# A change to a kernel

A Trainium2 kernel in raw Bass. Each change is traced through the code before it is run; then its result is given, and at the end why.

## The inputs

The reference program's inputs, by name, type and shape:

~~~text
x: float32 [1024, 512]
src: int32 [16384]
dst: int32 [16384]
L0_gnn_Wq: float32 [512, 512]
L0_gnn_bq: float32 [512]
L0_gnn_Wk: float32 [512, 512]
L0_gnn_bk: float32 [512]
L0_gnn_Wv: float32 [512, 512]
L0_gnn_bv: float32 [512]
L0_mix_W_in: float32 [512, 512]
L0_mix_b_in: float32 [512]
L0_mix_W_q: float32 [64, 4]
L0_mix_W_k: float32 [64, 4]
L0_mix_W_v: float32 [64, 64]
L0_mix_W_out: float32 [512, 512]
L0_mix_b_out: float32 [512]
L0_ffn_weight: float32 [512, 512]
L0_ffn_bias: float32 [512]
L1_gnn_Wq: float32 [2, 512, 512]
L1_gnn_bq: float32 [2, 512]
L1_gnn_Wk: float32 [2, 512, 512]
L1_gnn_Wv: float32 [2, 512, 512]
L1_gnn_Wo: float32 [2, 512, 512]
L1_gnn_bo: float32 [2, 512]
L1_gnn_W1: float32 [2, 256, 512]
L1_gnn_b1: float32 [2, 256]
L1_gnn_W2: float32 [2, 512, 256]
L1_gnn_b2: float32 [2, 512]
L1_gnn_g1: float32 [2, 512]
L1_gnn_beta1: float32 [2, 512]
L1_gnn_g2: float32 [2, 512]
L1_gnn_beta2: float32 [2, 512]
L1_gnn_ln_g: float32 [512]
L1_gnn_ln_b: float32 [512]
L1_mix_Wqkv: float32 [512, 1536]
L1_mix_Wout: float32 [512, 512]
L1_mix_bout: float32 [512]
L1_ffn_and_w1: float32 [160, 160]
L1_ffn_and_b1: float32 [160]
L1_ffn_and_w2: float32 [160, 160]
L1_ffn_and_b2: float32 [160]
L1_ffn_or_w1: float32 [160, 160]
L1_ffn_or_b1: float32 [160]
L1_ffn_or_w2: float32 [160, 160]
L1_ffn_or_b2: float32 [160]
L1_ffn_xor_w1: float32 [160, 160]
L1_ffn_xor_b1: float32 [160]
L1_ffn_xor_w2: float32 [160, 160]
L1_ffn_xor_b2: float32 [160]
~~~

## The kernel

This version passes the check below. Parts that the changes do not touch are left out, as marked.

~~~python
import numpy as np
import concourse.bass as bass
from concourse import mybir
from contextlib import ExitStack
N = 1024
D = 512
E = 16384
P = 128
TT = N // P
FC = D // P
EC = E // P
H = 8
# ... lines 13 to 26 left out
UNITS = H * TT
# ... lines 28 to 32 left out
FLIPS = [n for n in range(UNITS - 8) if n % 2 == 1]
FLIP_BUFFERS = 2
FLIPS_BEFORE = {n: i for i, n in enumerate(FLIPS)}
def attention_order():
    order = [("q", 0), ("q", 1), ("k", 0), ("k", 1)]
    for n in range(0, UNITS + LAG + 4, 2):
        m = n - LAG
        if 0 <= m < UNITS:
            order += [("flip" if i in FLIPS_BEFORE else "turn", i) for i in (m, m + 1)]
# ... lines 42 to 158 left out
def build(nc, a, out):
    fp32, fp32r, bf16, fp16, i32 = mybir.dt.float32, mybir.dt.float32r, mybir.dt.bfloat16, mybir.dt.float16, mybir.dt.int32
# ... lines 161 to 164 left out
    with ctx:
        def sb(name, shape, dt=fp32):
            return ctx.enter_context(nc.sbuf_tensor(name, shape, dt))
        def sem(name):
            return ctx.enter_context(nc.semaphore(name))
# ... lines 170 to 174 left out
        XT = sb("XT", [P, FC, N])
        qs_at = nc.sbuf_base
        QZ = sb("QZ", [P, 2, 2, N])
        QS = nc.alloc_sbuf_tensor_at("QS", [P, 2, 2, D], fp32r, offset=qs_at)
        ks_at = nc.sbuf_base
        KR = sb("KR", [P, 2, N])
        KS0 = nc.alloc_sbuf_tensor_at("KS0", [P, 2, N], fp32r, offset=ks_at)
        ag_at = nc.sbuf_base
        AG = sb("AG", [P, FC, N])
        mask_at = nc.sbuf_base
        MASK = sb("MASK", [P, TT, N])
        pt_at = nc.sbuf_base
        PT = sb("PT", [P, 12288])
        KS = [KS0, nc.alloc_sbuf_tensor_at("KS1", [P, 2, N], fp32r, offset=pt_at + 4 * 10240)]
        sm_at = nc.sbuf_base
        SM = sb("SM", [P, 2, N])
# ... lines 191 to 207 left out
        FL = sb("FL", [P, FLIP_BUFFERS, N])
        psum = ctx.enter_context(nc.psum_tensor("slots", [P, 4, N], fp32))
# ... lines 210 to 234 left out
        X0R, X0L = split_at("X0R", xt_at, [P, FC, N]), split_at("X0L", ag_at, [P, FC, N])
        Q0R, Q0L = split_at("Q0R", w_at + 4 * FC * D, [P, FC, N]), split_at("Q0L", qs_at, [P, FC, N])
        V0R, V0L = split_at("V0R", xn_at, [P, TT, D]), split_at("V0L", pt_at, [P, TT, D])
        P0R, P0L = ([split_at(f"P0{c}{n}", at + 4 * N * r, [P, TT, P]) for n, at in enumerate((pt_at + 4 * 10240, w_at + 4 * 2 * FC * D))]
# ... lines 239 to 247 left out
        def split_part(name, shape):
            n = shape[1] * shape[2]
            o[0] += n
            return split_at(name, mask_at + 4 * (5 * N + o[0] - n), shape)
# ... lines 252 to 267 left out
        ucol, wcol, crow = rl[:, 8:12], bns[:, 0:4], bns[:]
        xshift = nm[:]
        XN1 = PT[:, 4096:8192].rearrange("p (t d) -> p t d", t=TT)
        K1 = PT[:, 0:4096].rearrange("p (t d) -> p t d", t=TT)
        V1 = PT[:, 4096:8256].rearrange("p (t c n) -> p t c n", t=TT, c=FC)
        kvT1 = PT[:, 8256:8768].rearrange("p (c n) -> p c n", c=FC)
        kvm = PT[:, 9216:9728].rearrange("p (c n) -> p c n", c=FC)
        key_sums = PT[:, 11392:11520].rearrange("p (c e) -> p c e", c=FC)
        z1 = PT[:, 11520:11584].rearrange("p (t c e) -> p t c e", t=TT, c=FC)
        zx = PT[:, 4096:8192].rearrange("p (c t e n) -> p c t e n", c=FC, t=TT, e=2)
        blk = PT[:, 11264:11392]
        XTR, XTL = split_at("XTR", ag_at, [P, FC, N]), split_at("XTL", xt_at, [P, FC, N])
        WL = [split_at(f"WL{s}", w_at + 4 * FC * D * s, [P, FC, D]) for s in range(WSLOTS)]
        WKR = split_at("WKR", ks_at, [P, FC, D])
        QLOW, QHIGH = split_at("QLOW", qs_at, [P, FC, D]), split_at("QHIGH", qs_at + 4 * FC * D, [P, FC, D])
        v1_whole = QZ[:, 0].rearrange("p b n -> p (b n)").rearrange("p (k n) -> p k n", k=FC)
        W2R = split_at("W2R", w_at + 4 * FC * D * 2, [P, FC, D])
        ROUNDED = {"k1": WKR, "v1": QHIGH, "q1": WKR, "gv0": QHIGH}
        REST = {"v1": QLOW, **{name: WL[WSLOT[name]] for name in ("k1", "q1", "gv0")}}
        for l in range(L):
            ROUNDED.update({f"gq{l}": W2R, f"gk{l}": QHIGH, f"go{l}": W2R})
            REST.update({f"g{k}{l}": WL[WSLOT[f"g{k}{l}"]] for k in "qko"})
        M1R, M1L = QLOW, split_at("M1L", pt_at + 4 * 9216, [P, FC, D])
        SXR, AGR, AGL = split_at("SXR", x_at, [P, FC, N]), split_at("AGR", x_at, [P, FC, N]), split_at("AGL", ag_at, [P, FC, N])
        gv1_whole = PT[:, 0:FC * D].rearrange("p (k n) -> p k n", k=FC)
        Q1R, Q1L = split_at("Q1R", pt_at + 4 * 4096, [P, FC, N]), split_at("Q1L", pt_at, [P, FC, N])
        QT1 = PT[:, 0:4096].rearrange("p (c n) -> p c n", c=FC)
        PTr = PT[:, 0:8192].rearrange("p (b e u s q) -> p b e u s q", b=2, e=2, u=8, s=TT)
        SMs = [SM[:, 0, :], SM[:, 1, :], PT[:, 8192:9216], PT[:, 9216:10240]]
        GV = XN
        rT = nc.alloc_sbuf_tensor_at("rT", [64, P], fp32r, offset=ones_at)
        sel = nc.alloc_sbuf_tensor_at("sel", [64, TT, P], fp32r, offset=bc_at)
        HT = PT[:, 0:HG * 2 * N].rearrange("p (g n) -> p g n", g=HG)
        W1s = qz[:, 0:3 * GE]
        w2m = qz[:, 1504:1632].rearrange("p (g k) -> p g k", g=HG)
        YS = SM[:].rearrange("p a b -> p (a b)")
        b2bc = qz[:, 992:995]
        F6 = qz[:, 1024:1120].rearrange("p (t r j) -> p t r j", t=TT, r=2)
        Fr = nc.alloc_sbuf_tensor_at("Fr", [P, 2 * TT, P], fp32r, offset=pt_at + 4 * 8192)
        FT = nc.alloc_sbuf_tensor_at("FT", [P, 2 * N], fp32r, offset=qs_at + 4 * 2048)
        W1r = nc.alloc_sbuf_tensor_at("W1r", [P, 3 * GE], fp32r, offset=qs_at + 4 * 512)
        bits = ag[:, 0:512].rearrange("p (t j n) -> p t j n", t=TT, j=4)
        m16 = ag[:, 512:544].rearrange("p (t j) -> p t j", t=TT)
        i16 = ag[:, 544:560]
        i16m = ag[:, 560:576]
        flags = ag[:, 576:608].rearrange("p (t j) -> p t j", t=TT)
        ysel = ag[:, 608:656].rearrange("p (t r k) -> p t r k", t=TT, r=2)
        pick = ag[:, 656:680].rearrange("p (t k) -> p t k", t=TT)
        res = ag[:, 688:704].rearrange("p (t r) -> p t r", t=TT)
        act_on = ag[:, 704:712]
        oneh = ag[:, 768:1024].rearrange("p (t r n) -> p t r n", t=TT, r=2)
        sumc = ag[:, 1024:1040].rearrange("p (c t) -> p c t", c=2)
        gsum, g_neg, gsq = (ag[:, 1080 + 2 * n:1082 + 2 * n] for n in range(3))
        parking = [ag[:, at:at + D] for at in (1100, 2112, 3584)]
        ysum, neg_mean, ysq = (ag[:, 1040 + 8 * n:1048 + 8 * n] for n in range(3))
        squares = ag[:, 3072:3584]
        half_up, inv_std = ag[:, 1064:1072], ag[:, 1072:1080]
        yk = ag[:, 2048:2096].rearrange("p (t r k) -> p t r k", t=TT, r=2)
        psum_full, dve_evacuated, act_evacuated, xT_evacuated = (
            sem(n) for n in ("psum_full", "dve_evacuated", "act_evacuated", "xT_evacuated"))
        w_loaded = [sem(f"w_loaded{s}") for s in range(WSLOTS)]
        row_loaded = [sem(f"row_loaded{s}") for s in range(2)]
        x_loaded = [sem(f"x_loaded{j}") for j in range(4)]
        idx_loaded, cols_loaded, bd_loaded, nib_loaded, v1_loaded = (
            sem(n) for n in ("idx_loaded", "cols_loaded", "bd_loaded", "nib_loaded", "v1_loaded"))
        const_made, bd_cleared, blk_made, i16_made = (
            sem(n) for n in ("const_made", "bd_cleared", "blk_made", "i16_made"))
        pool_link, dve_link = sem("pool_link"), sem("dve_link")
        bounds_made, onehot_ready, onehot_used, mm_bounds = (
            sem(n) for n in ("bounds_made", "onehot_ready", "onehot_used", "minmax_made"))
        sums_made, bnd_made = sem("prefix_sums_made"), sem("bnd_made")
        state_moved, state_rounded, state_rest, state_whole, x_back, gv1_loaded = (
# ... lines 340 to 346 stand in the diff
        v_loaded, mixrows_loaded, ones_row_made, x_var, x_std, x_shift_made = (
            sem(n) for n in ("v_loaded", "mixrows_loaded", "ones_row_made", "x_var", "x_std", "x_shift_made"))
        wq_rounded, m_rounded, m0_split, wv_rounded, wv_split, x0_rounded, keys_normed = (
            sem(n) for n in ("wq_rounded", "m_rounded", "m0_split", "wv_rounded", "wv_split", "x0_rounded", "keys_normed"))
        counts_floored, logs_taken, mask_made = sem("counts_floored"), sem("logs_taken"), sem("mask_made")
        negm_made, masked0, probs0 = sem("negm_made"), sem("masked0"), sem("probs0")
        rows_normed, var_ready, std_ready = sem("rows_normed"), sem("var_ready"), sem("std_ready")
        keys_max_ready, keys_exp, queries_shifted, queries_exp, queries_normed = (
            sem(n) for n in ("keys_max_ready", "keys_exp", "queries_shifted", "queries_exp", "queries_normed"))
        x2_var, x2_std, x2_shift_made = (sem(n) for n in ("x2_var", "x2_std", "x2_shift_made"))
        wstat, wsign, wmean, ffn_row = sem("w_sums"), sem("w_signs"), sem("w_mean"), sem("ffn_row_used")
        kneg, kexp, x1_biased = sem("min_ready"), sem("elu_exp"), sem("x1_biased")
        probs, recips, bn_ready, state_ready, act_chunk_ready = (
            sem(n) for n in ("probs", "recips", "bn_ready", "state_ready", "act_chunk_ready"))
        q_rounded, q_split, k_rounded, sel_made = (sem(n) for n in ("q_rounded", "q_split", "k_rounded", "sel_made"))
        v0_rounded, q0_rounded, p0_rounded = (sem(n) for n in ("v0_rounded", "q0_rounded", "p0_rounded"))
        xT_rounded, w_rounded, w_split, x_spilled, ffn_made, ffn_added, z_inverted, z_spread_act, z_spread_dve = (
            sem(n) for n in ("xT_rounded", "w_rounded", "w_split", "x_spilled", "ffn_made", "ffn_added", "z_inverted", "z_spread_act", "z_spread_dve"))
        m1_rounded, q1_scaled_rounded, q1_scaled_split = (
            sem(n) for n in ("m1_rounded", "q1_scaled_rounded", "q1_scaled_split"))
        hid_ready, stored = sem("features_ready"), sem("stored")
        y_summed, mean_taken, y_squared = sem("y_summed"), sem("mean_taken"), sem("y_squared")
        g_summed, g_mean_taken, g_squared = sem("g_summed"), sem("g_mean_taken"), sem("g_squared")
        shift_added, out_summed, nibbles_added, hid_cleared, w1_split, sum_ready = (
            sem(n) for n in ("shift_added", "out_summed", "nibbles_added", "hid_cleared", "w1_split", "sum_coefficients_ready"))
        slot_of = lambda name, i: psum[:, INDEX[(name, i)] % 4, :]
        def evacuated(name, i):
            engine = JOBS[INDEX[(name, i)]][1]
            return {"dve": dve_evacuated, "act": act_evacuated, "dve_xT": xT_evacuated}[engine], EVAC_COUNT[(name, i)]
        def own_p0(i):
            return 1 if i in (5, 7) else 0
        def full(eng, name, i):
            eng.wait_ge(psum_full, INDEX[(name, i)] + 1)
            return slot_of(name, i)
        def done(eng, name, i):
            eng.wait_ge(*evacuated(name, i))
        def col(name, c=None):
            at, w = COLS[name]
            return cols[:, at:at + w] if c is None else cols[:, at + c:at + c + 1]
        def wtile(name):
            return W[:, WSLOT[name], :].rearrange("p (k n) -> p k n", k=FC)
        def split_source(eng, name):
            if name == "v1":
                eng.wait_ge(v1_loaded, 16)
                return v1_whole
            w_ready(eng, name)
            return wtile(name)
        def w_ready(eng, name):
            eng.wait_ge(w_loaded[WSLOT[name]], 16 * W_ROUND[name])
        def row(name):
            return BC[:, ROWS.index(name) % 2, :]
        def row_ready(eng, name):
            n = ROWS.index(name)
            eng.wait_ge(row_loaded[n % 2], 16 * (n // 2 + 1))
        def pt_free(eng, l, n):
            g = n // 4
            if g >= 2:
                eng.wait_ge(psum_full, INDEX[(f"agg{l}g", g - 2)] + 1)
            else:
# ... lines 406 to 412 stand in the diff
            half = n // 2 % 2 * 4
            copy_out(PTr[:, g % 2, n % 2, half:half + 4, :, :].rearrange("p b s q -> p s b q"), f"turn{l}g", n,
                     lambda s: s.rearrange("p (s b q) -> p s b q", s=TT, b=4))
        LAST_USE = {
            "wqT": ("M", 1), "wkT": ("score0", TT - 1), "winT": ("attn0", TT - 1), "win": ("xmT", 0),
            "wout": ("mixM", 0), "ffn": ("ffn", 3), "k1": ("k1", 3), "q1": ("q1", 3),
            "wout1": ("mixout1", 3)}
        for l in range(L):
            LAST_USE.update({"gv0": ("gv0", 3), f"gq{l}": (f"q{l}g", H - 1), f"gk{l}": (f"k{l}g", H - 1),
                             f"go{l}": (f"wo{l}", 3), f"w12{l}": (f"f{l}", 3)})
        block = ctx.enter_context(nc.Block())
        @block.sync
        def _(sp):
            sp.dma_start(idx_i, a["idx"]).then_inc(idx_loaded, 16)
            def load_row(n):
                sp.dma_start(BC[:, n % 2, :], a["rows"][n:n + 1, :].broadcast_to([P, D])).then_inc(row_loaded[n % 2], 16)
            def load_weight(name):
                s = WSLOT[name]
                if W_BEFORE[name]:
                    sp.wait_ge(psum_full, INDEX[LAST_USE[W_BEFORE[name]]] + 1)
                if name.startswith("w12"):
                    l = int(name[-1])
                    sp.dma_start(W[:, s, :], a["w12"][l]).then_inc(w_loaded[s], 16)
                else:
                    sp.dma_start(wtile(name), a[name].rearrange("(k p) n -> p k n", p=P)).then_inc(w_loaded[s], 16)
            for name in ("wqT", "wkT"):
                load_weight(name)
            x_v = a["x"].rearrange("(t p) d -> p t d", p=P)
            for j in range(4):
                sp.dma_start(X[:, 2 * j:2 * j + 2, :], x_v[:, 2 * j:2 * j + 2, :]).then_inc(x_loaded[j], 16)
            load_weight("winT")
            sp.dma_start(bias_rows, a["brows"].unsqueeze(0).broadcast_to([P, 2, D])).then_inc(bias_rows_loaded, 16)
            sp.dma_start(wqn, a["wq"].rearrange("(c p) n -> p c n", p=P)).then_inc(wqn_loaded, 16)
            sp.dma_start(cols[:], a["cols"]).then_inc(cols_loaded, 16)
            sp.dma_start(wkn, a["wk"].rearrange("(c p) n -> p c n", p=P)).then_inc(wkn_loaded, 16)
            sp.dma_start(wv0, a["v0"].rearrange("(k p) n -> p k n", p=P)).then_inc(v_loaded, 16)
            sp.dma_start(QF[32:34, :], a["mixrows"]).then_inc(mixrows_loaded, 16)
            for name, _ in WEIGHTS[3:6]:
                load_weight(name)
            sp.wait_ge(psum_full, INDEX[("mixout", 3)] + 1)
            load_row(0)
            load_row(1)
            load_weight("k1")
            sp.dma_start(v1_whole, a["v1"].rearrange("(k p) n -> p k n", p=P)).then_inc(v1_loaded, 16)
            for name in ("q1", "wout1", "gv0", "gq0", "gk0"):
                load_weight(name)
            spill_v = a["spill"].rearrange("p (t d) -> p t d", t=TT)
            for j in range(4):
                done(sp, "mixout1", j)
# ... lines 462 to 480 stand in the diff
                    sp.dma_start(gv1_whole, a["gv1"].rearrange("(k p) n -> p k n", p=P)).then_inc(gv1_loaded, 16)
# ... lines 482 to 492 stand in the diff
            sp.wait_ge(psum_full, INDEX[(f"wo{L - 1}", 3)] + 1)
            sp.dma_start(X[:], spill_v).then_inc(x_back, 16)
            sp.wait_ge(hid_cleared, 1)
            for at in range(0, P, 32):
                for r0, n, row0 in ((0, 2, 0), (44, 3, 2)):
                    sp.dma_start(W1s[at + row0:at + row0 + n, :].rearrange("r (k e) -> r k e", k=3),
                                 a["nw1"][:, r0:r0 + n, :].rearrange("k r e -> r k e")).then_inc(nib_loaded, 16)
                sp.dma_start(W1s[at + 5:at + 6, :], a["nb1"]).then_inc(nib_loaded, 16)
            for g in range(HG):
                for k in range(3):
                    h0, h1 = max(GU * g, GE * k), min(GU * (g + 1), GE * (k + 1))
                    if h0 < h1:
                        sp.dma_start(w2m[h0 - GU * g:h1 - GU * g, g, k:k + 1],
                                     a["nw2"][k:k + 1, h0 - GE * k:h1 - GE * k].rearrange("k e -> e k")).then_inc(nib_loaded, 16)
            sp.dma_start(b2bc, a["nb2"].broadcast_to([P, 3])).then_inc(nib_loaded, 16)
            sp.wait_ge(stored, 32)
        @block.gpsimd
        def _(pool):
            links = [0]
            def link(ins):
                links[0] += 1
                ins.then_inc(pool_link, 1)
                pool.wait_ge(pool_link, links[0])
            def head_mask(m):
                link(nc.gpsimd.memset(m, 1.0))
                m4 = m.rearrange("p c (h r) -> p c h r", r=R)
                link(nc.gpsimd.affine_select(out=m4, in_=m4, compare_op=ALU.is_ge, fill=0.0, base=0,
                                             pattern=[[P, FC], [-DH, H], [0, R]], channel_multiplier=1))
                return nc.gpsimd.affine_select(out=m4, in_=m4, compare_op=ALU.is_ge, fill=0.0, base=DH - 1,
                                               pattern=[[-P, FC], [DH, H], [0, R]], channel_multiplier=-1)
            nc.gpsimd.memset(bd_flat, 0.0)
            nc.gpsimd.memset(bdv, 0.0).then_inc(bd_cleared, 1)
            link(nc.gpsimd.memset(ident[:], 0.0))
            nc.gpsimd.affine_select(out=ident[:], in_=ident[:], compare_op=ALU.not_equal, fill=1.0, base=0,
                                    pattern=[[-1, P]], channel_multiplier=1).then_inc(const_made, 1)
            nc.gpsimd.iota(iota, [[1, N]], base=0, channel_multiplier=0,
                           allow_small_or_imprecise_dtypes=True).then_inc(const_made, 1)
            nc.gpsimd.iota(lo8, [[0, 1]], base=0, channel_multiplier=P,
                           allow_small_or_imprecise_dtypes=True).then_inc(const_made, 1)
            nc.gpsimd.iota(lo127, [[0, 1]], base=P - 1, channel_multiplier=P,
                           allow_small_or_imprecise_dtypes=True).then_inc(const_made, 1)
            nc.gpsimd.iota(c8, [[1, EC]], base=0, channel_multiplier=0,
                           allow_small_or_imprecise_dtypes=True).then_inc(const_made, 1)
            for m, fill, first_m in ((earlier, 1.0, -1), (upto, -1.0, 0)):
                link(nc.gpsimd.memset(m, fill))
                nc.gpsimd.affine_select(out=m, in_=m, compare_op=ALU.is_ge, fill=0.0, base=first_m,
                                        pattern=[[1, TT]], channel_multiplier=-1).then_inc(sums_made, 1)
            nc.gpsimd.memset(zeros, 0.0).then_inc(const_made, 1)
            pool.wait_ge(const_made, 6)
            nc.gpsimd.memset(qsT[32:34, :], 1.0).then_inc(ones_row_made, 1)
            pool.wait_ge(ones_row_made, 1)
            nc.gpsimd.memset(ones[:], 1.0).then_inc(const_made, 1)
            head_mask(hm).then_inc(const_made, 1)
            for i in range(TT + 2):
                if i < TT:
                    done(pool, "adjT", 6)
                    done(pool, "adjT", 7)
                    if i >= 2:
                        pool.wait_ge(masked0, i - 1)
                    nc.gpsimd.tensor_scalar(negm[:, i % 2, :], adj0[:, i, :], -NEG, NEG, ALU.mult, ALU.add).then_inc(negm_made, 1)
                if i >= 2:
                    pool.wait_ge(logs_taken, i - 1)
                    nc.gpsimd.tensor_tensor(MASK[:, i - 2, :], MASK[:, i - 2, :], KR[:, i % 2, :],
                                            ALU.add).then_inc(mask_made, 1)
                if i < TT:
                    if i >= 2:
                        pool.wait_ge(mask_made, i - 1)
                    nc.gpsimd.tensor_scalar(KR[:, i % 2, :], MASK[:, i, :], 1.0, None, ALU.max).then_inc(counts_floored, 1)
                    link(nc.gpsimd.tensor_scalar(MASK[:, i, :], MASK[:, i, :], 0.5, NO_EDGE, ALU.is_lt, ALU.mult))
            def add_ffn(j):
                xs = X[:, 2 * j:2 * j + 2, :]
                pool.wait_ge(ffn_made, j + 1)
# ... lines 565 to 640 left out
        def _(act):
# ... lines 642 to 669 left out
            for hf in range(2):
                half = slice(hf * 4, hf * 4 + 4)
                act.wait_ge(x_var, hf + 1)
                nc.scalar.activation(rstd[:, half], rstd[:, half], ACT.Sqrt).then_inc(x_std, 1)
# ... lines 674 to 925 left out
            copy_out(FT[:, N:2 * N], "fT", 1)
            for i in range(1, 2 * HG, 2):
                src = full(act, "hid", i)
                nc.scalar.activation(HT[0:GU, i // 2, N:2 * N], src[0:GU, :], ACT.Relu).then_inc(act_evacuated, 1)
            copy_out(YS[:, N:2 * N], "y", 1)
# ... lines 931 to 934 left out
        def _(dve):
# ... lines 936 to 1019 left out
            def x_scale(hf):
                half = slice(hf * 4, hf * 4 + 4)
                dve.wait_ge(x_std, hf + 1)
                link(nc.vector.reciprocal(rstd[:, half], rstd[:, half]))
                nc.vector.scalar_tensor_tensor(xshift[:, half], mv[:, half, 0], -1.0, rstd[:, half],
                                               ALU.mult, ALU.mult).then_inc(x_shift_made, 1)
            for hf in range(2):
                half = slice(hf * 4, hf * 4 + 4)
# ... lines 1028 to 1031 left out
                nc.vector.tensor_scalar(rstd[:, half], mv[:, half, 1], EPS, None, ALU.add).then_inc(x_var, 1)
# ... lines 1033 to 1264 left out
                dve.wait_ge(q1_scaled_rounded, j + 1)
                nc.vector.tensor_tensor(Q1L[:, j, :], QT1[:, j, :], Q1R[:, j, :].bitcast(fp32), ALU.subtract).then_inc(q1_scaled_split, 1)
            copy_out(GV[:, 4:6, :], "gv0", 2, two)
            for j in range(2, 4):
                dve.wait_ge(q1_scaled_rounded, j + 1)
                nc.vector.tensor_tensor(Q1L[:, j, :], QT1[:, j, :], Q1R[:, j, :].bitcast(fp32), ALU.subtract).then_inc(q1_scaled_split, 1)
            dve.wait_ge(x1_biased, TT)
            for j in range(4):
                src = two(full(dve, "mixout1", j))
                nc.vector.tensor_tensor(X[:, 2 * j:2 * j + 2, :], src, X[:, 2 * j:2 * j + 2, :], ALU.add).then_inc(dve_evacuated, 1)
            def branch_and_norm(name, bias, g, be, own):
                for c in range(FC):
                    src = full(dve, name, c)
                    nc.vector.scalar_tensor_tensor(XT[:, c, :], src, col(bias, c), XT[:, c, :],
                                                   ALU.add, ALU.add).then_inc(dve_evacuated, 1)
                    done(dve, name, c)
                    nc.vector.bn_stats(st[:, 2 * c, :], XT[:, c, 0:D])
                    link(nc.vector.bn_stats(st[:, 2 * c + 1, :], XT[:, c, D:N]))
                    link(nc.vector.bn_aggr(mv[:, c, :], st[:, 2 * c:2 * c + 2, :]))
                    if c == FC - 2:
                        batchnorm(g, be, 0, FC - 1, own)
                batchnorm(g, be, FC - 1, FC, own)
            def batchnorm(g, be, c0, c1, own):
                std(c1, c0)
                scale, shift = bns[:, c0:c1], bns[:, FC + c0:FC + c1]
                link(nc.vector.tensor_tensor(scale, rstd[:, c0:c1], col(g)[:, c0:c1], ALU.mult))
                link(nc.vector.tensor_tensor(shift, mv[:, c0:c1, 0], scale, ALU.mult))
                nc.vector.tensor_tensor(shift, col(be)[:, c0:c1], shift, ALU.subtract).then_inc(bn_ready, 1)
                bn_rounds[0] += 1
                dve.wait_ge(bn_ready, bn_rounds[0])
                for c in range(c0, c1):
                    if c in own:
                        nc.vector.tensor_scalar(XT[:, c, :], XT[:, c, :], bns[:, c:c + 1], bns[:, 4 + c:5 + c],
                                                ALU.mult, ALU.add).then_inc(state_ready, 1)
            bn_rounds = [0]
            for l in range(L):
                if l:
                    dve.wait_ge(state_rounded, FC)
                    for j in range(4):
                        if j % 2 == 0:
                            copy_out(GV[:, 2 * j:2 * j + 2, :], f"gv{l}", j, two)
                        js = slice(2 * j * P, 2 * (j + 1) * P)
                        dve.wait_ge(psum_full, INDEX[(f"gv{l}", j)] + 1)
                        nc.vector.tensor_tensor(XTL[:, :, js], XT[:, :, js], SXR[:, :, js].bitcast(fp32), ALU.subtract).then_inc(state_rest, 1)
                for step, n in attention_order():
                    if step == "q":
                        if n or l:
                            dve.wait_ge(q_rounded, H * l + n)
                            dve.wait_ge(q_split, H * l + n)
                        src = full(dve, f"q{l}g", n)
                        nc.vector.tensor_scalar(QF[:], src[:, 0:D], col(f"gbq{l}", n // 2), DH ** -0.5,
                                                ALU.add, ALU.mult).then_inc(dve_evacuated, 1)
                    elif step == "k":
                        src = full(dve, f"k{l}g", n)
                        dve.wait_ge(k_rounded, H * l + n + 1)
                        own, hs = KS[n // 2 % 2], slice(n % 2 * D, (n % 2 + 1) * D)
                        nc.vector.tensor_tensor(own[:, 1, hs], src[:, 0:D], own[:, 0, hs].bitcast(fp32),
                                                ALU.subtract).then_inc(dve_evacuated, 1)
                    elif step == "score":
                        src = full(dve, f"score{l}g", n)
                        if n >= SMB and n - SMB in FLIPS_BEFORE:
                            dve.wait_ge(flipped, len(FLIPS) * l + FLIPS_BEFORE[n - SMB] + 1)
                        elif n >= SMB:
                            dve.wait_ge(psum_full, INDEX[(f"turn{l}g", n - SMB)] + 1)
                        elif n >= 2:
                            dve.wait_ge(psum_full, INDEX[("mixout1", 3) if l == 0 else ("turn0g", UNITS - 1)] + 1)
                        nc.vector.tensor_tensor_reduce(out=SMs[n % SMB], in0=src, in1=MASK[:, unit(n)[2], :],
                                                       scale=-1.0, scalar=-0.1 * NO_EDGE, op0=ALU.add, op1=ALU.min,
                                                       accum_out=nm[:, n % 8:n % 8 + 1]).then_inc(dve_evacuated, 1)
                    elif step == "turn":
                        if JOBS[INDEX[(f"turn{l}g", n)]][1] == "dve":
                            turned(dve, copy_out, l, n)
                    elif step == "flip":
# ... lines 1338 to 1344 stand in the diff
                        src = full(dve, f"rsum{l}g", n)
                        if n or l:
                            before = (f"rsum_bc{l}g", n - 1) if n else ("rsum_bc0g", H // 2 - 1)
                            dve.wait_ge(psum_full, INDEX[before] + 1)
                        dve.wait_ge(sel_made, 1)
                        link(nc.vector.tensor_copy(rT[0:16, :], src[0:16, 0:P]))
                        nc.vector.tensor_tensor(rT[32:48, :], src[0:16, 0:P], rT[0:16, :].bitcast(fp32),
                                                ALU.subtract).then_inc(dve_evacuated, 1)
                    elif step == "rsum_bc":
                        done(dve, f"agg{l}g", 4 * n + 3)
                        src = full(dve, f"rsum_bc{l}g", n)
                        nc.vector.tensor_tensor(AG[:, n, :], AG[:, n, :], src, ALU.mult).then_inc(dve_evacuated, 1)
                        if n == H // 2 - 1:
                            dve.wait_ge(last_agg_rounded, l + 1)
                            nc.vector.tensor_tensor(AGL[:, n, :], AG[:, n, :], AGR[:, n, :].bitcast(fp32), ALU.subtract).then_inc(last_agg_rest, 1)
                    if step in ("turn", "flip") and n % 16 == 15:
                        dve.wait_ge(probs, UNITS * l + n + 1)
                        if n > 16 or l:
                            dve.wait_ge(psum_full, INDEX[(f"rsum{l}g", n // 16 - 1) if n > 16 else ("rsum0g", H // 2 - 1)] + 1)
                        own = ls[:, n // 16 % 2, :]
                        link(nc.vector.scalar_tensor_tensor(rl[:], own, 1e-16, own, ALU.add, ALU.max))
                        nc.vector.reciprocal(rl[:], rl[:]).then_inc(recips, 1)
                dve.wait_ge(state_whole, FC * (l + 1))
                branch_and_norm(f"wo{l}", f"gbo{l}", f"g1{l}", f"be1{l}", (0, 1, 3))
                dve.wait_ge(act_chunk_ready, 3 * l + 1)
                branch_and_norm(f"f{l}", f"gb2{l}", f"g2{l}", f"be2{l}", (0, 3))
            made = {}
            def step(key, ins):
                ins.then_inc(dve_link, 1)
                links[0] += 1
                made[key] = links[0]
            own = TT - 2
            for t in range(own + 1):
                if t < own:
                    src = full(dve, "gT", t // 2) if t % 2 == 0 else slot_of("gT", t // 2)
                    step(("stats", t), nc.vector.bn_stats(st[:, t, :], two(src)[:, t % 2, :]))
                if t >= 1:
                    dve.wait_ge(dve_link, made["stats", t - 1])
                    step(("moments", t - 1), nc.vector.bn_aggr(mv[:, t - 1, :], st[:, t - 1, :]))
                if t == TT // 2 + 1:
                    dve.wait_ge(dve_link, made["moments", TT // 2 - 1])
                    var(TT // 2)
            row_ready(dve, "L1_gnn_ln_g")
            for n in range(TT + 1):
                t = n
                if t < TT:
                    if t >= 2:
                        dve.wait_ge(y_summed, t - 1)
                    src = two(slot_of("gT", t // 2))[:, t % 2, :]
                    ins = nc.vector.scalar_tensor_tensor(SM[:, t % 2, 0:D], src, mv[:, t, 0:1], row("L1_gnn_ln_g"),
                                                         ALU.subtract, ALU.mult)
                    if t % 2 == 0:
                        step(("scaled", t), ins)
                    else:
                        ins.then_inc(dve_evacuated, 1)
                if n == 0:
                    continue
                if n == 1:
                    inverse(TT // 2)
                    dve.wait_ge(shift_added, TT)
                if n == 3:
                    dve.wait_ge(g_squared, 2)
                    nc.vector.tensor_scalar(rstd[:, own:TT], gsq, 1.0 / D, EPS, ALU.mult, ALU.add)
                    var(own, TT // 2)
                if n == 4:
                    inverse(TT, TT // 2)
                t = n - 1
                if t % 2 == 0:
                    dve.wait_ge(dve_link, made["scaled", t])
                else:
                    dve.wait_ge(*evacuated("gT", t // 2))
                if t < TT - 1:
                    nc.vector.scalar_tensor_tensor(X[:, t, :], SM[:, t % 2, 0:D], rstd[:, t:t + 1], X[:, t, :], ALU.mult, ALU.add,
# ... lines 1418 to 1466 left out
            copy_out(FT[:, 0:N], "fT", 0)
# ... lines 1468 to 1474 left out
            for i in range(0, 2 * HG, 2):
                src = full(dve, "hid", i)
                nc.vector.tensor_scalar(HT[0:GU, i // 2, 0:N], src[0:GU, :], 0.0, None, ALU.max).then_inc(dve_evacuated, 1)
            copy_out(YS[:, 0:N], "y", 0)
# ... lines 1479 to 1503 left out
        def _(pe):
            waited = {}
            def wait(s, v):
                if waited.get(id(s), 0) < v:
                    pe.wait_ge(s, v)
                    waited[id(s)] = v
            def begin(name, i):
                j = INDEX[(name, i)]
                if j >= 4:
                    wait(*evacuated(*JOBS[j - 4][0]))
                return slot_of(name, i)
            def need(name, *idx):
                for i in idx:
                    wait(*evacuated(name, i))
# ... lines 1518 to 1566 left out
            def split_weight(name):
                wait(w_split, SPLIT_WEIGHTS.index(name) + 1)
# ... lines 1569 to 1591 left out
            def mixer_step(name, i):
# ... lines 1593 to 1627 left out
                elif name == "kq":
                    need("wqk", 0)
                    wait(wcol_made, 2)
# ... lines 1631 to 1754 left out
            for name, j in AFTER_ATTN0:
                if name in ("xT1", "xT2"):
                    xT(int(name[-1]), j)
                elif name == "ffn":
                    wait(wsign, 1)
# ... lines 1760 to 1804 left out
            for c in range(FC):
                slot = begin("zb", c)
                wait((z_spread_act, z_spread_dve)[c % 2], c // 2 + 1)
# ... lines 1808 to 1812 left out
            wait(q1_scaled_split, 4)
# ... lines 1814 to 1820 left out
            def state(n, c):
                l, after_ffn = (n - 1) // 2, n % 2 == 0
                if after_ffn and c in (1, 2):
                    wait(act_chunk_ready, 3 * l + 1 + c)
                elif after_ffn:
                    wait(state_ready, 5 * l + (4 if c == 0 else 5))
                elif c == FC - 2:
                    wait(act_chunk_ready, 3 * l + 1)
                else:
                    wait(state_ready, 5 * l + 1 + min(c, 2))
# ... lines 1831 to 1837 left out
            def both_heads(l, n):
                pair, _, t = unit(n)
                b = n // 8
                wait(q_rounded, H * l + b + 1)
                wait(q_split, H * l + b + 1)
# ... lines 1843 to 1853 left out
            def project(l, c, chunks):
                wr, wl = split_weight(f"go{l}")
                slot, cs = slot_of(f"wo{l}", c), slice(c * P, (c + 1) * P)
                for k in chunks:
                    if k < H // 2 - 1:
                        wait(agg_rest, (H // 2 - 1) * l + k + 1)
                    else:
                        wait(last_agg_rest, l + 1)
# ... lines 1862 to 1867 left out
            def from_state(slot, name, l, n, early):
# ... lines 1869 to 1871 left out
                if l:
                    wait(state_rest, 2 * (n % 2 + 1))
                elif not early:
                    wait(state_moved, 16)
                return parts(slot[:, 0:D], lambda k: (wr[:, k, cs], wl[:, k, cs]), lambda k: (xr[:, k, hs], XTL[:, k, hs]), FC)
            for l in range(L):
# ... lines 1878 to 1880 left out
                for step, n in attention_order():
# ... lines 1882 to 1891 left out
                    elif step == "turn":
                        wait(probs, UNITS * l + n + 1)
# ... lines 1894 to 1896 left out
                    elif step == "rsum":
                        wait(recips, H // 2 * l + n + 1)
# ... lines 1899 to 1902 left out
                    elif step == "rsum_bc":
                        need(f"rsum{l}g", n)
                        wait(sel_made, 1)
# ... lines 1906 to 1908 left out
                    elif step == "agg":
                        need(f"gv{l}", 2, 3)
                        for i in range(4 * n, 4 * n + 4):
                            if i in FLIPS_BEFORE:
                                moved(wait, l, i)
# ... lines 1914 to 1937 left out
                begin("gT", j)
                turn_chunks(j, range(FC - 1))
            for j in range(4):
                end(turn_chunks(j, [FC - 1]))
            pe.wait_ge(hid_ready, 1)
            for q in range(2):
                slot = begin("fT", q)
                for n in range(TT):
                    last = turn(slot[:, n * P:(n + 1) * P], Fr[:, q * TT + n, :].bitcast(fp32))
                end(last)
            pe.wait_ge(w1_split, 1)
            for i in range(2 * HG):
                slot = begin("hid", i)
                need("fT", i % 2)
                for hf in range(2):
                    at = i % 2 * N + hf * D
                    last = mm(slot[0:GU, hf * D:(hf + 1) * D], W1r[:, i // 2 * GU:(i // 2 + 1) * GU], FT[:, at:at + D], True, True)
                end(last)
            for j in range(2):
                slot = begin("y", j)
                for g in range(HG):
                    need("hid", 2 * g + j)
                for hf in range(2):
                    at = j * N + hf * D
                    for g in range(HG):
                        last = mm(slot[32 * g:32 * g + 32, hf * D:(hf + 1) * D], w2m[0:GU, g, :], HT[0:GU, g, at:at + D], True, True)
                end(last)
            for j in range(2):
                slot = begin("yT", j)
                need("y", j)
                for n in range(TT):
                    last = turn(slot[:, n * P:(n + 1) * P], YS[:, (j * TT + n) * P:(j * TT + n + 1) * P])
                end(last)
def kernel(**inputs):
    import concourse.bacc as bacc
    from concourse.bass_utils import run_bass_kernel_spmd
    g = {k: np.asarray(v) for k, v in inputs.items()}
    def chunks(v):
        return v.reshape(-1, P).T
    src, dst = g["src"].reshape(EC, P), g["dst"].reshape(EC, P)
    vec = {"bq": g["L0_gnn_bq"], "bk": g["L0_gnn_bk"], "b_in": g["L0_mix_b_in"]}
    names = {"gbq": "bq", "gbo": "bo", "gb2": "b2", "g1": "g1", "be1": "beta1", "g2": "g2", "be2": "beta2", "gb1": "b1"}
    for l in range(L):
        vec.update({f"{k}{l}": g[f"L1_gnn_{v}"][l] for k, v in names.items()})
    wqkv = g["L1_mix_Wqkv"]
    nets = ("and", "or", "xor")
    arrays = {
        "idx": np.concatenate([dst.T, src.T, dst], axis=1),
        "x": g["x"],
        "cols": np.concatenate([chunks(vec[n]) for n in COLS], axis=1),
        "rows": np.stack([g[n] for n in ROWS]),
        "mixrows": np.stack([g["L0_gnn_bv"], g["L0_mix_b_out"]]),
        "brows": np.stack([g["L0_gnn_bk"], g["L0_gnn_bq"]]), "wq": g["L0_gnn_Wq"], "wk": g["L0_gnn_Wk"],
        "wqT": g["L0_gnn_Wq"].T, "wkT": g["L0_gnn_Wk"].T, "v0": g["L0_gnn_Wv"],
        "winT": g["L0_mix_W_in"].T, "win": g["L0_mix_W_in"], "wout": g["L0_mix_W_out"],
        "mq": g["L0_mix_W_q"], "mk": g["L0_mix_W_k"], "mv": g["L0_mix_W_v"],
        "ffn": g["L0_ffn_weight"],
        "q1": wqkv[:, 0:D], "k1": wqkv[:, D:2 * D], "v1": wqkv[:, 2 * D:3 * D], "wout1": g["L1_mix_Wout"],
        "nw1": np.stack([g[f"L1_ffn_{k}_w1"] for k in nets]),
        "nb1": np.concatenate([g[f"L1_ffn_{k}_b1"] for k in nets])[None],
        "nw2": np.stack([g[f"L1_ffn_{k}_w2"][:, 64] for k in nets]),
        "nb2": np.stack([g[f"L1_ffn_{k}_b2"][64:65] for k in nets], axis=1),
    }
    for l in range(L):
        for k in "qkvo":
            arrays[f"g{k}{l}"] = g[f"L1_gnn_W{k}"][l].T
    fold = lambda w: w.reshape(-1, P, w.shape[1]).transpose(1, 0, 2).reshape(P, -1)
    arrays["w12"] = np.stack([np.concatenate([fold(g["L1_gnn_W1"][l].T), fold(g["L1_gnn_W2"][l].T)], axis=1)
                              for l in range(L)])
    nc = bacc.Bacc("TRN2", target_bir_lowering=False, num_devices=1, dynamic_dma_scratch_size=4096)
    feed, aps = {}, {}
    for name, v in arrays.items():
# ... lines 2010 to 2016 stand in the diff
    r = run_bass_kernel_spmd(nc, [feed], core_ids=[0])
    return r.results[0]["out_0"]
~~~

## The check

Each version is built for the chip and then run in the instruction-level simulator with its race detector on. The run must end, and the outputs must be finite and agree with the reference within bounds. A version can fail by a data race, a semaphore race, a deadlock, NaN or inf, wrong values, a read of memory that it has not written, or a refusal by the build. The simulator fills memory that was never written with NaN and refuses most reads of bytes that still belong to an earlier tile. The race detector takes semaphore waits and drains, with what follows from them, as order. Queue order serves between TensorE's matmuls and transposes, except in the row-tile case below; on another engine it does not order a compute instruction's write after an earlier compute instruction's read, whatever the distance. It also counts as data races, when nothing orders them, two engines on one PSUM bank and 32-partition quadrant, reads included; two matmuls from different row tiles of one tiling mode into one bank and quadrant; and two Pool instructions in which different Q7 cores both read or both write the same 16 partitions, the cores being counted from each operand's start partition. A wait on an engine's compute instruction covers its earlier compute instructions. Most reads of SBUF or PSUM bytes last written under another tensor's name are refused, padding included.

## Change 1, to the kernel above

~~~diff
--- before.py
+++ after.py
@@ -340,7 +340,7 @@
             sem(n) for n in ("state_moved", "state_rounded", "state_rest", "state_whole", "x_back", "gv1_loaded"))
         agg_rounded, agg_rest, last_agg_rounded, last_agg_rest = (
             sem(n) for n in ("agg_rounded", "agg_rest", "last_agg_rounded", "last_agg_rest"))
-        flipped, blocks_out, blocks_moved = sem("flipped"), sem("blocks_out"), [sem(f"blocks_moved{r}") for r in range(2)]
+        flipped, blocks_out, blocks_moved = sem("flipped"), [sem(f"blocks_out{r}") for r in range(FLIP_BUFFERS)], [sem(f"blocks_moved{r}") for r in range(4)]
         neg_dst_made, distances_made, dst_rows_ready = sem("neg_dst_made"), sem("distances_made"), sem("dst_rows_ready")
         wqn_loaded, wkn_loaded, bias_rows_loaded, wcol_made, ucol_made = (
             sem(n) for n in ("wqn_loaded", "wkn_loaded", "bias_rows_loaded", "wcol_made", "ucol_made"))
@@ -406,7 +406,7 @@
                 eng.wait_ge(psum_full, INDEX[("mixout1", 3) if l == 0 else ("gv1", 3)] + 1)
         def moved(wait, l, n):
             i = len(FLIPS) * l + FLIPS_BEFORE[n]
-            wait(blocks_moved[i % 2], 16 * 4 * (i // 2 + 1))
+            wait(blocks_moved[i % 4], 16 * 4 * (i // 4 + 1))
         def turned(eng, copy_out, l, n):
             g = n // 4
             pt_free(eng, l, n)
@@ -462,19 +462,21 @@
                 sp.dma_start(spill_v[:, 2 * j:2 * j + 2, :], X[:, 2 * j:2 * j + 2, :]).then_inc(x_spilled, 16)
             sp.wait_ge(x_spilled, 16 * 4)
             sp.dma_start(SXR[:].bitcast(fp32), XTR[:].bitcast(fp32)).then_inc(state_moved, 16)
-            def move_blocks(l, n):
+            def blocks_away(l, n):
                 i = len(FLIPS) * l + FLIPS_BEFORE[n]
                 sp.wait_ge(flipped, i + 1)
-                if i >= 2:
-                    sp.wait_ge(blocks_moved[i % 2], 16 * 4 * (i // 2))
-                sp.dma_start(a["blocks"][i % 2], FL[:, i % FLIP_BUFFERS, :]).then_inc(blocks_out, 16)
-                sp.wait_ge(blocks_out, 16 * (i + 1))
+                if i >= 4:
+                    sp.wait_ge(blocks_moved[i % 4], 16 * 4 * (i // 4))
+                sp.dma_start(a["blocks"][i % 4], FL[:, i % FLIP_BUFFERS, :]).then_inc(blocks_out[i % FLIP_BUFFERS], 16)
+            def blocks_back(l, n):
+                i = len(FLIPS) * l + FLIPS_BEFORE[n]
+                half = n // 2 % 2 * 4
+                sp.wait_ge(blocks_out[i % FLIP_BUFFERS], 16 * (i // FLIP_BUFFERS + 1))
                 pt_free(sp, l, n)
-                half = n // 2 % 2 * 4
                 for j in range(4):
                     sp.dma_start(PTr[32 * j:32 * j + 32, n // 4 % 2, n % 2, half:half + 4, :, :].rearrange("p b s q -> p b (s q)"),
-                                 a["blocks"][i % 2, :, 256 * j:256 * j + 256].rearrange("(b r) x -> r b x", b=4)
-                                 ).then_inc(blocks_moved[i % 2], 16)
+                                 a["blocks"][i % 4, :, 256 * j:256 * j + 256].rearrange("(b r) x -> r b x", b=4)
+                                 ).then_inc(blocks_moved[i % 4], 16)
             for l in range(L):
                 if l:
                     sp.wait_ge(psum_full, INDEX[("agg0g", UNITS // 4 - 1)] + 1)
@@ -482,11 +484,14 @@
                     for name in ("gq1", "gk1"):
                         load_weight(name)
                 for n in FLIPS:
-                    move_blocks(l, n)
+                    blocks_away(l, n)
+                    if n != FLIPS[0]:
+                        blocks_back(l, FLIPS[FLIPS_BEFORE[n] - 1])
                     if n == 45:
                         load_weight(f"w12{l}")
                     if n == 49:
                         load_weight(f"go{l}")
+                blocks_back(l, FLIPS[-1])
             sp.wait_ge(psum_full, INDEX[(f"rsum_bc{L - 1}g", H // 2 - 1)] + 1)
             load_row(2)
             load_row(3)
@@ -1338,7 +1343,7 @@
                         i = len(FLIPS) * l + FLIPS_BEFORE[n]
                         dve.wait_ge(probs, UNITS * l + n + 1)
                         if i >= FLIP_BUFFERS:
-                            dve.wait_ge(blocks_out, 16 * (i - FLIP_BUFFERS + 1))
+                            dve.wait_ge(blocks_out[i % FLIP_BUFFERS], 16 * (i // FLIP_BUFFERS))
                         nc.vector.transpose(FL[:, i % FLIP_BUFFERS, :].rearrange("p (j s q) -> p s j q", s=TT, j=4),
                                             SMs[n % SMB].rearrange("p (s j q) -> p s j q", s=TT, j=4)).then_inc(flipped, 1)
                     elif step == "rsum":
@@ -2010,7 +2015,7 @@
         v = np.ascontiguousarray(v)
         feed[f"in_{name}"] = v
         aps[name] = nc.dram_tensor(f"in_{name}", v.shape, mybir.dt.from_np(v.dtype), kind="ExternalInput").ap()
-    aps["blocks"] = nc.dram_tensor("blocks", (2, P, N), mybir.dt.float32, kind="Internal").ap()
+    aps["blocks"] = nc.dram_tensor("blocks", (4, P, N), mybir.dt.float32, kind="Internal").ap()
     aps["spill"] = nc.dram_tensor("spill", (P, TT * D), mybir.dt.float32, kind="Internal").ap()
     out = nc.dram_tensor("out_0", (N, D), mybir.dt.float32, kind="ExternalOutput").ap()
     build(nc, aps, out)
~~~

### Trace

1. The hunks in order.
- Semaphores: `blocks_out` goes from one to two, `blocks_moved` from two to four.
- `moved`: index `i % 4`, value `64*(i//4+1)`.
- SP helper: `move_blocks` is split into `blocks_away` (FL to DRAM `blocks[i % 4]`) and `blocks_back` (DRAM to `PTr`).
- SP loop: `blocks_back` runs one flip behind, with a last call after the loop.
- DVE flip: waits on `blocks_out[i % 2]` for `16*(i//2)`.
- DRAM: `blocks` has four slots.

2. Counts. UNITS = 64, so FLIPS is 1, 3, ..., 55: 28 entries, with i = 28*l + index. FLIP_BUFFERS is 2. Since 28 is divisible by 2 and 4, the slot residues restart at 0 in layer 1.

3. The FL buffers. Can flip i overwrite FL[i % 2] before its DMA has read it?
- i = 0 and 1 do not wait.
- i = 2 waits `blocks_out[0] >= 16`, the increment of away(0).
- i = 15 waits `blocks_out[1] >= 112`. Odd transfers 1, 3, ..., 13 are seven, so 112 is the full completion of away(13).
- i = 28 waits `blocks_out[0] >= 224`, fourteen transfers, the last being away(26).
The other way, SP has `sp.wait_ge(flipped, i + 1)` before reading FL. Both directions are closed.

4. Can a `blocks_out` wait be filled by partial increments of two DMAs? The Trainium skill's page "DMA: Bandwidth & Descriptors" warns that two transfers in flight on one semaphore can fill a count early. SP order is away(0), away(1), back(0), away(2), back(1), away(3), back(2). away(2) and away(0) share semaphore 0, but back(0) has waited for `blocks_out[0] >= 16` before away(2) is issued. In general back(i), with value `16*(i//2+1)`, precedes away(i+2). The two transfers that can be in flight, i and i+1, are on different semaphores, so each wait has one meaning.

5. The DRAM slots. back(i) reads `blocks[i % 4]` after waiting for the full 16 of away(i); that orders write before read. The bytes have been written: away covers all [P, N], and the four column slices 256*j cover 1024. Is slot reuse ordered? away(4) waits `blocks_moved[0] >= 64`, all four DMAs of back(0). away(27) waits `blocks_moved[3] >= 384`; moves 3, 7, 11, 15, 19, 23 give six times 64. away(28) waits `blocks_moved[0] >= 448`, seven moves up to 24. Each waited move was issued three away steps earlier. The slot race does not arise.

6. `blocks_moved` seen by PE. For i = 5, `moved` waits `blocks_moved[1] >= 128`. Increments of move 9 cannot mix in, because away(9) waited for 128 before back(9) was issued. Four DMAs share one semaphore, but only their total of 64 is waited for. PE's cached `wait` sees rising values on each semaphore. This count holds.

7. The PT destination. Does delaying the return change who may still read `PTr`? `blocks_back` recomputes `half = n // 2 % 2 * 4` and calls `pt_free(sp, l, n)` with the previous n, matching its destination. For n = 9, group 2, it waits for agg 0. For n = 55, group 13, it waits for agg 11. Groups below 2 take the `mixout1` or `gv1` branch. PT overwrite protection is retained.

8. Layer boundary. After n = 55 the loop has issued back(53), then `blocks_back(l, FLIPS[-1])` issues back(55). The wait for `agg0g` 15 and the load of `gv1_whole` into PT follow. agg 13 waits for n = 53 and n = 55 through `moved`, so those writes have landed before agg 15 on PE's queue. In layer 1, `n != FLIPS[0]` skips the return at n = 1, whose predecessor was already returned; n = 3 returns n = 1. None is lost or repeated.

9. Deadlock by the added lag. agg g needs the return of n = 4g+3, and that return is now issued only after `flipped` for n = 4g+5. Can DVE reach flip 4g+5 without agg g? It needs probs 4g+5 and the scores ahead of it in `attention_order`. Flips m, m+1 enter in iteration n = m + LAG, so 4g+5 enters at m = 4g+4. If agg g entered before those scores, DVE and PE would block each other. The placement of "agg" is in left-out lines. The printed bound `UNITS + LAG + 4` gives a last m of 66, two iterations beyond the last turn at m = 62, so consumers trail the turns; an agg at m = 4g+6 would leave flip 4g+5 already queued. This is unproved but supported.

10. SP blocking on `pt_free`. back(4g-5) enables agg g-2. Before it, SP needs flip 4g-3 and, for its own destination, agg g-4, plus an old slot return. DVE or ACT turns of group g wait for agg g-2, while flip 4g-3 precedes them in the order. Flip i waits for away(i-2), which stands after back(i-4) on SP; back(i-4) needs only an agg two groups older. These edges run backward and make no cycle.

11. Weight loads inside the loop. At n = 45, back(43) is issued and back(45) is not when `load_weight(w12)` may wait for a PE job. Could that job stand behind agg 11, which needs 45? agg 11 also needs 47, which followed this load before the change as well, so the job had to precede agg 11 already. agg 10 needs 43 at most, which is issued. At n = 49 the same holds: agg 12 needs 49 and 51, and agg 11 needs 47, already issued. No cycle is added.

12. Resources and legality. Three more semaphores join the printed list, which is well under the 256 on the core that the Trainium skill's overview gives, of which some are reserved. SBUF is unchanged; DRAM grows by two 512 KiB slots. The operands keep their shapes and engines. Every printed use of the two changed names is indexed, including `moved`.

13. Weighing. Data order, counts and layer boundaries close on printed waits. The riskiest new access is away(i+4) overwriting a DRAM slot, closed by `sp.wait_ge(blocks_moved[i % 4], 16 * 4 * (i // 4))`. The remaining doubt is a deadlock if agg sits too early in the hidden order; the loop bound speaks against it. The forecast is a pass.

Verdict before the run: it passes the check (chance of passing: 84 in 100).

### Result

The version passed the check. It also gave the right result on a Trainium2 chip.

## Why change 1 passed

A near version failed with a semaphore race:

~~~text
SemaphoreRace: DVE (I-4459) waits for semaphore $141 blocks_out >= 16, which can be met by SP (I-138) (incremented it to 16) and also by SP (I-140) (incremented it to 32): on hardware the wait may pass after either.
~~~

From that version to this one:

~~~diff
--- before.py
+++ after.py
@@ -341,5 +341,5 @@
         agg_rounded, agg_rest, last_agg_rounded, last_agg_rest = (
             sem(n) for n in ("agg_rounded", "agg_rest", "last_agg_rounded", "last_agg_rest"))
-        flipped, blocks_out, blocks_moved = sem("flipped"), sem("blocks_out"), [sem(f"blocks_moved{r}") for r in range(4)]
+        flipped, blocks_out, blocks_moved = sem("flipped"), [sem(f"blocks_out{r}") for r in range(FLIP_BUFFERS)], [sem(f"blocks_moved{r}") for r in range(4)]
         neg_dst_made, distances_made, dst_rows_ready = sem("neg_dst_made"), sem("distances_made"), sem("dst_rows_ready")
         wqn_loaded, wkn_loaded, bias_rows_loaded, wcol_made, ucol_made = (
@@ -468,9 +468,9 @@
                 if i >= 4:
                     sp.wait_ge(blocks_moved[i % 4], 16 * 4 * (i // 4))
-                sp.dma_start(a["blocks"][i % 4], FL[:, i % FLIP_BUFFERS, :]).then_inc(blocks_out, 16)
+                sp.dma_start(a["blocks"][i % 4], FL[:, i % FLIP_BUFFERS, :]).then_inc(blocks_out[i % FLIP_BUFFERS], 16)
             def blocks_back(l, n):
                 i = len(FLIPS) * l + FLIPS_BEFORE[n]
                 half = n // 2 % 2 * 4
-                sp.wait_ge(blocks_out, 16 * (i + 1))
+                sp.wait_ge(blocks_out[i % FLIP_BUFFERS], 16 * (i // FLIP_BUFFERS + 1))
                 pt_free(sp, l, n)
                 for j in range(4):
@@ -1344,5 +1344,5 @@
                         dve.wait_ge(probs, UNITS * l + n + 1)
                         if i >= FLIP_BUFFERS:
-                            dve.wait_ge(blocks_out, 16 * (i - FLIP_BUFFERS + 1))
+                            dve.wait_ge(blocks_out[i % FLIP_BUFFERS], 16 * (i // FLIP_BUFFERS))
                         nc.vector.transpose(FL[:, i % FLIP_BUFFERS, :].rearrange("p (j s q) -> p s j q", s=TT, j=4),
                                             SMs[n % SMB].rearrange("p (s j q) -> p s j q", s=TT, j=4)).then_inc(flipped, 1)
~~~

The easiest place to break is the FL reuse. The new SP order issues `blocks_away` for flip 1 before `blocks_back` waits for flip 0, so two outgoing DMAs can be in flight.

The near version put both on one `blocks_out`. Flip i = 2 on DVE waited for 16*(2-2+1) = 16, and the message names two SP increments, to 16 and to 32, that can meet it. The Trainium skill's DMA page gives the chip's reason: up to 16 SDMA engines finish independently, so parts of a later DMA can fill the count. FL[:, 0, :] could then be overwritten while still being read.

The passing version writes `.then_inc(blocks_out[i % FLIP_BUFFERS], 16)`. Flips i and i+1 use different semaphores. The next DMA on the same one, i+2, is issued only after `blocks_back` for i has waited for 16*(i//2+1). Each value thus has one meaning, and DVE's 16*(i//2) is the full completion of flip i-2.

In the kernel before the change one semaphore sufficed, because `sp.wait_ge(blocks_out, 16 * (i + 1))` followed each outgoing DMA at once.

The DRAM slots are held by `sp.wait_ge(blocks_moved[i % 4], 16 * 4 * (i // 4))`, and `blocks_back(l, FLIPS[-1])` returns flip 55 before layer 1 loads `gv1_whole` into PT.

The trace in hindsight. The forecast was right. Step 4 decided it: it gave the order away(0), away(1), back(0), away(2), and showed that the pair in flight sits on two semaphores, which is exactly what the near version lacked.

Recounted: 28 flips a layer; 112 at i = 15, 224 at i = 28; 384 and 448 for `blocks_moved` at i = 27 and 28.

Step 9 rested on left-out lines of `attention_order`, inferring the place of "agg" from the loop bound. Step 11 did not name the awaited PE jobs: `LAST_USE` is printed, but `W_BEFORE` and the job order are in left-out lines, so it argued from the passing kernel before the change. Also, "well under the 256" in step 12 on a total not formed. The simulator pass and the correct chip run settle the deadlock doubt for this version, and the build settles the semaphore total.

To carry over. When a DMA's completion wait is moved behind the issue of the next DMA, check whether both increment one semaphore. Give each DMA in flight whose completion is waited for separately its own, and check that the next use of each is issued only after a wait for its previous full count.
